# A change to a kernel

A Trainium2 kernel in Tile for eight cores. Each change is traced through the code before it is run; then its result is given, and at the end why.

## The inputs

From the reference program:

~~~python
kernel_name = 'mk_conv_attn_hybrid_d2_conv_nhwc384_r4_f24f1f'
~~~

The reference program's inputs, by name, type and shape, before any split over the cores:

~~~text
x: bfloat16 [32, 16, 16, 96]
L0_conv_w_qkv: bfloat16 [96, 288]
L0_conv_b_qkv: bfloat16 [288]
L0_conv_w_proj: bfloat16 [96, 96]
L0_conv_b_proj: bfloat16 [96]
L1_attn_qkv_w: bfloat16 [96, 288]
L1_attn_qkv_b: bfloat16 [288]
L1_attn_proj_w: bfloat16 [96, 96]
L1_attn_proj_b: bfloat16 [96]
L1_attn_lambda_k1: bfloat16 [12, 8]
L1_attn_lambda_v1: bfloat16 [12, 8]
L1_attn_lambda_k2: bfloat16 [12, 8]
L1_attn_lambda_v2: bfloat16 [12, 8]
L1_ffn_gate_w: bfloat16 [96, 4]
L1_ffn_gate_b: bfloat16 [4]
L1_ffn_w1: bfloat16 [4, 96, 384]
L1_ffn_b1: bfloat16 [4, 384]
L1_ffn_w2: bfloat16 [4, 384, 96]
L1_ffn_b2: bfloat16 [4, 96]
~~~

## The kernel

This version passes the check below.

~~~python
import math
from contextlib import ExitStack
import numpy as np
import ml_dtypes
import concourse.bass as bass
import concourse.tile as tile
from concourse import mybir
from concourse.libnrt import ArmIdentity
from concourse.kernels.custom_comms.operand import get_peer_info
F32 = mybir.dt.float32
BF16 = mybir.dt.bfloat16
I32 = mybir.dt.int32
AF = mybir.ActivationFunctionType
OP = mybir.AluOpType
AX = mybir.AxisListType
PSUM = bass.MemoryType.PSUM
C = 96
NH = 12
HD = 8
NE = 4
HID = 384
SCALE = HD ** -0.5
LAMBDA_INIT = 0.8 - 0.6 * math.exp(-0.3 * (2 - 1))
_PA = {ArmIdentity(k, n=128).logical: ArmIdentity(k, n=128).pa for k in range(128)}
NCH = 2
T = 512
WARM = (0, 0, 0)
LIMIT = 1e30
ONE2 = 1.0019378662109375
def input_shard_spec():
    return {"x": (("core_a", "core_b", "hbm"), None, None, None)}
def _consts():
    f = np.zeros((128, 96 * 3 + 4 + 24), np.float32)
    i = np.arange(96)
    same = (i[:, None] // HD) == (i[None, :] // HD)
    d = (i[:, None] % HD).astype(np.float64) - (i[None, :] % HD)
    f[:96, 0:96] = np.where(same, np.exp(-(d ** 2) / (2 * 0.5 ** 2)), 0.0)
    f[:96, 96:192] = same
    f[:96, 192:288] = np.where((i[:, None] // 3) == (i[None, :] // 3), -1.0 / 768.0, 0.0)
    for hh in range(4):
        f[:96, 288 + hh] = ((i // HD) % 4) == hh
    f[:24, 292:316] = -np.eye(24)
    b = np.zeros((128, 128 * 3 + 2), np.float32)
    b[:, 0:128] = np.eye(128)
    for im in range(2):
        for w in range(2):
            for r in range(8):
                for u in range(2):
                    for hh in range(2):
                        p = ((im * 16 + w * 8 + r) * 2 + u) * 2 + hh
                        q = ((im * 2 + w) * 2 + u) * 16 + r * 2 + hh
                        b[p, 128 + q] = 1.0
    for w in range(2):
        for j in range(4):
            for rh in range(16):
                b[w * 64 + j * 16 + rh, 256 + j * 32 + w * 16 + rh] = 1.0
    b[0:64, 384] = 1.0
    b[64:128, 385] = 1.0
    return f, b.astype(ml_dtypes.bfloat16)
def kernel(tc, ins, outs):
    nc = tc.nc
    out = outs[0]
    fc_np, bc_np = _consts()
    fc_d = nc.inline_tensor(fc_np, name="fconst")
    bc_d = nc.inline_tensor(bc_np, name="bconst")
    with ExitStack() as es:
        cst = es.enter_context(tc.tile_pool(name="cst", bufs=1))
        wk = es.enter_context(tc.tile_pool(name="wk", bufs=1))
        x_tm = [wk.tile([128, 4, C], BF16, name=f"x_tm{c}") for c in range(NCH)]
        xv = ins["x"].rearrange("(c i) h (w j) d -> c (i h w) (j d)", c=NCH, j=4)
        nc.sync.dma_start(out=x_tm[0][:].rearrange("p j c -> p (j c)"), in_=xv[0])
        nc.scalar.dma_start(out=x_tm[1][:].rearrange("p j c -> p (j c)"), in_=xv[1])
        bc = cst.tile([128, 386], BF16, name="bc")
        nc.sync.dma_start(out=bc[:], in_=bc_d[:, :])
        ident, permx, permo, ind = bc[:, 0:128], bc[:, 128:256], bc[:, 256:384], bc[:, 384:386]
        fc = cst.tile([128, 316], F32, name="fc")
        nc.scalar.dma_start(out=fc[:], in_=fc_d[:, :])
        gmask, bones, ggrp = fc[0:96, 0:96], fc[0:96, 96:192], fc[0:96, 192:288]
        hmask, selm = fc[0:96, 288:292], fc[0:24, 292:316]
        nc.scalar.preload_act_table_set("natural_log_exp_and_others")
        wq0 = cst.tile([96, 288], BF16, name="wq0")
        nc.sync.dma_start(out=wq0[:], in_=ins["L0_conv_w_qkv"][:, :])
        ws = [cst.tile([97, 2, 288], BF16, name=f"ws{c}") for c in range(NCH)]
        for c in range(NCH):
            nc.gpsimd.dma_start(out=ws[c][96:97], in_=ins["L0_conv_b_qkv"][None, None, :].broadcast_to([1, 2, 288]))
        wp0 = cst.tile([97, 96], BF16, name="wp0")
        nc.sync.dma_start(out=wp0[0:96, :], in_=ins["L0_conv_w_proj"][:, :])
        nc.sync.dma_start(out=wp0[96:97, :], in_=ins["L0_conv_b_proj"][None, :])
        lqkv = cst.tile([97, 288], BF16, name="lqkv")
        nc.sync.dma_start(out=lqkv[0:96, :], in_=ins["L1_attn_qkv_w"][:, :])
        nc.sync.dma_start(out=lqkv[96:97, :], in_=ins["L1_attn_qkv_b"][None, :])
        lam = cst.tile([96, 4], BF16, name="lam")
        wp1 = cst.tile([96, 96], BF16, name="wp1")
        t1 = [cst.tile([97, 2, 96], BF16, name=f"t1{c}") for c in range(NCH)]
        gw = cst.tile([97, NE], BF16, name="gw")
        w1 = cst.tile([97, NE, HID], BF16, name="w1")
        w2 = cst.tile([128, NE * 3, C], BF16, name="w2")
        b2blk = cst.tile([16, 4, C], BF16, name="b2blk")
        eps = cst.tile([128, 1], F32, name="eps")
        ones = cst.tile([128, 64], BF16, name="ones")
        vflat = [wk.tile([128, 4 * NH * 18], BF16, name=f"vbd{c}") for c in range(NCH)]
        vbd = [t[:].rearrange("p (g h u e) -> p g h u e", g=4, h=NH, u=2) for t in vflat]
        xn = [wk.tile([97, T], BF16, name=f"xn{c}") for c in range(NCH)]
        oT = [wk.tile([97, 4, 128], BF16, name=f"oT{c}") for c in range(NCH)]
        xaT = [wk.tile([97, 4, 128], BF16, name=f"xaT{c}") for c in range(NCH)]
        xfT = [wk.tile([97, 4, 128], BF16, name=f"xfT{c}") for c in range(NCH)]
        qa = [wk.tile([97, 4, 128], BF16, name=f"qa{c}") for c in range(NCH)]
        nc.vector.memset(eps[:], 1e-5)
        mhalf = cst.tile([128, 4], F32, name="mhalf")
        nc.vector.memset(mhalf[:], -0.5)
        ebase = cst.tile([128, 4, NE], F32, name="ebase")
        nc.vector.memset(ebase[:], math.e)
        wtile = cst.tile([128, 256], BF16, name="wtile")
        nc.vector.memset(wtile[:].bitcast(F32), ONE2)
        def one_row(eng, t):
            eng.memset(t.bitcast(F32), ONE2)
        one_row(nc.vector, ones[:])
        for c in range(NCH):
            one_row(nc.vector, xn[c][96:97, :])
        for c in range(NCH):
            nc.vector.memset(vflat[c][:].bitcast(F32), 0.0)
            for u in range(2):
                nc.vector.memset(vbd[c][u * 64:(u + 1) * 64, :, :, u, 8:9], 1.0)
        for t in (oT[0], xaT[0], oT[1], xaT[1], qa[0], qa[1], xfT[0], xfT[1]):
            one_row(nc.gpsimd, t[96:97].rearrange("p j t -> p (j t)"))
        for k, nme in enumerate(("k1", "v1", "k2", "v2")):
            nc.sync.dma_start(out=lam[:, k:k + 1], in_=ins["L1_attn_lambda_" + nme].rearrange("h (d o) -> (h d) o", o=1))
        nc.sync.dma_start(out=wp1[:], in_=ins["L1_attn_proj_w"][:, :])
        for c in range(NCH):
            nc.gpsimd.dma_start(out=t1[c][96:97], in_=ins["L1_attn_proj_b"][None, None, :].broadcast_to([1, 2, 96]))
        nc.sync.dma_start(out=gw[0:96, :], in_=ins["L1_ffn_gate_w"][:, :])
        nc.sync.dma_start(out=gw[96:97, :], in_=ins["L1_ffn_gate_b"][None, :])
        nc.sync.dma_start(out=w1[0:96, :, :], in_=ins["L1_ffn_w1"].rearrange("e d h -> d e h"))
        nc.gpsimd.dma_start(out=w1[96:97, :, :], in_=ins["L1_ffn_b1"][None, :, :])
        nc.gpsimd.dma_start(out=w2[:], in_=ins["L1_ffn_w2"].rearrange("e h d -> (e h) d").rearrange("(n p) d -> p n d", p=128))
        nc.gpsimd.memset(b2blk[:], 0.0)
        for j in range(4):
            nc.gpsimd.dma_start(out=b2blk[j * 4:(j + 1) * 4, j, :], in_=ins["L1_ffn_b2"][:, :])
        gm = cst.tile([96, 96], F32, name="gm")
        rcs = wk.tile([128, 4, NH, 2], F32, name="rcs")
        x2s = [wk.tile([128, 4, C], F32, name=f"x2_{c}") for c in range(NCH)]
        qT = [wk.tile([96, T], BF16, name=f"qT{c}") for c in range(NCH)]
        kT = [wk.tile([96, T], BF16, name=f"kT{c}") for c in range(NCH)]
        qx = [wk.tile([96, 4, T], BF16, name=f"qx{c}") for c in range(NCH)]
        sc = [wk.tile([128, 4, NE], F32, name=f"sc{c}") for c in range(NCH)]
        vare = wk.tile([128, 4], F32, name="vare")
        ge = [wk.tile([128, 4, NE], F32, name=f"ge{c}") for c in range(NCH)]
        gates = [wk.tile([128, 4, NE], F32, name=f"gt{c}") for c in range(NCH)]
        def setup(mm):
            lprod = cst.tile([96, 2], F32, name="lprod")
            nc.gpsimd.tensor_tensor(out=lprod[:], in0=lam[:, 0:4:2], in1=lam[:, 1:4:2], op=OP.mult)
            ps = mm()
            nc.tensor.matmul(ps[0:96, 0:2], lhsT=bones, rhs=lprod[:], start=True, stop=True)
            lexp = cst.tile([96, 2], F32, name="lexp")
            nc.scalar.activation(lexp[:], ps[0:96, 0:2], AF.Exp)
            lsc = cst.tile([96, 1], F32, name="lsc")
            nc.gpsimd.tensor_tensor(out=lsc[:], in0=lexp[:, 0:1], in1=lexp[:, 1:2], op=OP.subtract)
            nc.gpsimd.tensor_scalar(out=lsc[:], in0=lsc[:], scalar1=-SCALE, scalar2=SCALE * (1.0 - LAMBDA_INIT), op0=OP.mult, op1=OP.add)
            nc.gpsimd.tensor_scalar(out=gm[:], in0=gmask, scalar1=lsc[:, 0:1], scalar2=None, op0=OP.mult)
        def layernorm(src, c, nm, xT, mm, sl, late=False):
            st = wk.tile([128, 4, 6], F32, name=f"{nm}st{c}{sl}")
            mv = wk.tile([128, 4, 2], F32, name=f"{nm}mv{c}{sl}")
            for j in range(4):
                nc.vector.bn_stats(st[:, j, :], src[j])
            for j in range(4):
                nc.vector.bn_aggr(mv[:, j, :], st[:, j, :])
            rs = wk.tile([128, 4], F32, name=f"{nm}rs{c}{sl}")
            if late:
                nc.vector.tensor_scalar(out=vare[:], in0=mv[:, :, 1], scalar1=1e-5, scalar2=None, op0=OP.add)
                nc.gpsimd.tensor_tensor(out=rs[:], in0=vare[:], in1=mhalf[:], op=OP.pow)
            else:
                yield
                nc.scalar.activation(rs[:], mv[:, :, 1], AF.Ln, bias=eps[:, 0:1])
                nc.scalar.activation(rs[:], rs[:], AF.Exp, scale=-0.5)
            yield
            if not late:
                nb = wk.tile([128, 2], F32, name=f"{nm}nb{c}{sl}")
                nc.vector.scalar_tensor_tensor(out=nb[:], in0=mv[:, 2:4, 0], scalar=-1.0, in1=rs[:, 2:4], op0=OP.mult, op1=OP.mult)
            xh = [wk.tile([128, C], BF16, name=f"{nm}xh{c}{j}{sl}") for j in range(4)]
            pt = [mm(BF16) for _ in range(2)]
            for j in ((0, 1, 2, 3) if late else (0, 2, 1, 3)):
                if j < 2 or late:
                    nc.vector.tensor_scalar(out=xh[j][:], in0=src[j], scalar1=mv[:, j, 0:1], scalar2=rs[:, j:j + 1],
                                            op0=OP.subtract, op1=OP.mult)
                else:
                    nc.scalar.activation(xh[j][:], src[j], AF.Identity, bias=nb[:, j - 2:j - 1], scale=rs[:, j:j + 1])
            for j in range(4):
                nc.tensor.transpose(pt[j // 2][0:96, (j % 2) * 128:(j % 2 + 1) * 128], xh[j][:], ident)
            yield
            for half in range(2):
                o_ = xT[0:96, half * 2:half * 2 + 2, :].rearrange("p j t -> p (j t)")
                if half == 0 or late:
                    nc.vector.tensor_copy(out=o_, in_=pt[half][0:96, 0:256])
                else:
                    nc.scalar.copy(out=o_, in_=pt[half][0:96, 0:256])
            yield
        def prep(c, mm):
            x = x_tm[c]
            xsq = wk.tile([128, 4, C], BF16, name=f"xsq{c}")
            nc.scalar.activation(xsq[:, 0:2], x[:, 0:2], AF.Square)
            nc.vector.tensor_tensor(out=xsq[:, 2:4], in0=x[:, 2:4], in1=x[:, 2:4], op=OP.mult)
            pst = mm()
            for j in range(4):
                nc.tensor.matmul(pst[0:96, 0:2], lhsT=x[:, j, :], rhs=ind, start=(j == 0), stop=(j == 3))
            for j in range(4):
                nc.tensor.matmul(pst[0:96, 2:4], lhsT=xsq[:, j, :], rhs=ind, start=(j == 0), stop=(j == 3))
            sst = wk.tile([96, 4], F32, name=f"sst{c}")
            nc.vector.tensor_copy(out=sst[:], in_=pst[0:96, 0:4])
            yield
            pg = pst[0:96, 8:12]
            nc.tensor.matmul(pg, lhsT=ggrp, rhs=sst[:], start=True, stop=True)
            pt = mm(BF16)
            for j in range(4):
                nc.tensor.transpose(pt[0:96, j * 128:(j + 1) * 128], x[:, j, :], permx)
            gg = wk.tile([96, 4], F32, name=f"gg{c}")
            nc.vector.tensor_copy(out=gg[:], in_=pg)
            gv = wk.tile([96, 2], F32, name=f"gv{c}")
            for i in range(2):
                nc.vector.scalar_tensor_tensor(out=gv[:, i:i + 1], in0=gg[:, i:i + 1], scalar=gg[:, i:i + 1], in1=gg[:, 2 + i:3 + i], op0=OP.mult, op1=OP.add)
            nc.vector.tensor_scalar(out=gv[:], in0=gv[:], scalar1=0.0, scalar2=-1e-5, op0=OP.min, op1=OP.add)
            yield
            grs = wk.tile([96, 2], F32, name=f"grs{c}")
            ptv = pt[0:96, 0:512].rearrange("q (j i v h) -> q i v j h", j=4, i=2, v=4)
            xo = [xn[c][0:96, i * 256:(i + 1) * 256].rearrange("q (v j h) -> q v j h", v=4, j=4) for i in range(2)]
            nc.scalar.activation(xo[0], ptv[:, 0], AF.Identity, bias=gg[:, 0:1])
            nc.scalar.activation(grs[:], gv[:], AF.Ln, scale=-1.0)
            nc.scalar.activation(grs[:], grs[:], AF.Exp, scale=-0.5)
            nc.scalar.activation(xo[1], ptv[:, 1], AF.Identity, bias=gg[:, 1:2])
            yield
            pq, pk = [], []
            for i in range(2):
                nc.vector.tensor_scalar(out=ws[c][0:96, i, :], in0=wq0[:], scalar1=grs[:, i:i + 1], scalar2=None, op0=OP.mult)
            for i in range(2):
                xi = xn[c][:, i * 256:(i + 1) * 256]
                pq.append(mm())
                nc.tensor.matmul(pq[i][0:96, 0:256], lhsT=ws[c][:, i, 0:96], rhs=xi, start=True, stop=True)
                pk.append(mm())
                nc.tensor.matmul(pk[i][0:96, 0:256], lhsT=ws[c][:, i, 96:192], rhs=xi, start=True, stop=True)
            pv = mm()
            for i in range(2):
                for w in range(2):
                    nc.tensor.matmul(pv[:, (i * 2 + w) * 96:(i * 2 + w + 1) * 96], lhsT=xn[c][:, i * 256 + w * 128:i * 256 + (w + 1) * 128],
                                     rhs=ws[c][:, i, 192:288], start=True, stop=True)
            yield
            for i in range(2):
                cols = slice(i * 256, (i + 1) * 256)
                nc.scalar.activation(qT[c][:, cols], pq[i][0:96, 0:256], AF.Copy, scale=SCALE)
                nc.scalar.copy(out=kT[c][:, cols], in_=pk[i][0:96, 0:256])
                for hh in range(4):
                    eng = nc.gpsimd if hh == 3 else nc.vector
                    eng.tensor_scalar(out=qx[c][:, hh, cols], in0=qT[c][:, cols], scalar1=hmask[:, hh:hh + 1], scalar2=None, op0=OP.mult)
                yield
            for u in range(2):
                o_ = vbd[c][u * 64:(u + 1) * 64, :, :, u, 0:8]
                i_ = pv[u * 64:(u + 1) * 64, 0:384].rearrange("p (g h d) -> p g h d", g=4, h=NH)
                nc.vector.tensor_copy(out=o_, in_=i_)
            yield
        def win(i, fn):
            for w in range(2):
                for u in range(2):
                    fn(u, w, i * 256 + (w * 2 + u) * 64)
        def rowmax(c, i, mm):
            kx = wk.tile([96, 4, 256], BF16, name=f"kx{c}{i}")
            for hh in range(4):
                nc.vector.tensor_scalar(out=kx[:, hh, :], in0=kT[c][:, i * 256:(i + 1) * 256], scalar1=hmask[:, hh:hh + 1], scalar2=None, op0=OP.mult)
            mrow = wk.tile([24, 24, 128], BF16, name=f"mrow{c}{i}")
            mx = wk.tile([128, 3, 8], BF16, name=f"mx{c}{i}")
            for g in range(3):
                s = mm()
                win(i, lambda u, w, t0: nc.tensor.matmul(
                    s[u * 64:(u + 1) * 64, w * 256:(w + 1) * 256], lhsT=qT[c][g * 32:(g + 1) * 32, t0:t0 + 64],
                    rhs=kx[g * 32:(g + 1) * 32, :, t0 - i * 256:t0 - i * 256 + 64], start=True, stop=True))
                nc.vector.tensor_reduce(mx[:, g, :], s[:].rearrange("p (h s) -> p h s", s=64), axis=AX.X, op=OP.max)
            pm = mm(BF16)
            nc.tensor.transpose(pm[0:24, 0:128], mx[:].rearrange("p g h -> p (g h)"), ident)
            mT = wk.tile([24, 128], BF16, name=f"mT{c}{i}")
            nc.vector.tensor_copy(out=mT[:], in_=pm[0:24, 0:128])
            for k in range(24):
                nc.vector.tensor_scalar(out=mrow[:, k, :], in0=mT[:], scalar1=selm[:, k:k + 1], scalar2=None, op0=OP.mult)
            return mrow
        def scores(c, i, mm, sl=""):
            mrow = rowmax(c, i, mm) if sl else None
            p = wk.tile([128, 3, 2, 4, 64], BF16, name=f"p{c}{i}{sl}")
            for g in range(3):
                s = mm()
                win(i, lambda u, w, t0: nc.tensor.matmul(
                    s[u * 64:(u + 1) * 64, w * 256:(w + 1) * 256], lhsT=kT[c][g * 32:(g + 1) * 32, t0:t0 + 64],
                    rhs=qx[c][g * 32:(g + 1) * 32, :, t0:t0 + 64], start=True, stop=not sl))
                if sl:
                    for u in range(2):
                        nc.tensor.matmul(s[u * 64:(u + 1) * 64, :], lhsT=ones[0:24, 0:64],
                                         rhs=mrow[:, g * 8:(g + 1) * 8, u * 64:(u + 1) * 64], start=False, stop=True)
                nc.scalar.activation(p[:, g].rearrange("p w h t -> p (w h t)"), s[:], AF.Exp)
            return p
        def values(c, i, p, mm, sl=""):
            po = mm()
            for h in range(NH):
                for w in range(2):
                    nc.tensor.matmul(po[w * 64:(w + 1) * 64, h * 18:h * 18 + 18], lhsT=p[:, h // 4, w, h % 4, :],
                                     rhs=vbd[c][:, i * 2 + w, h, :, :], start=True, stop=True)
            pov = po[:, 0:216].rearrange("p (h u e) -> p h u e", u=2, e=9)
            rc = rcs[:, c * 2 + i]
            nc.vector.reciprocal(rc, pov[:, :, :, 8])
            o = [wk.tile([128, C], BF16, name=f"o{c}{i}{u}{sl}") for u in range(2)]
            for u in range(2):
                nc.vector.tensor_tensor(out=o[u][:].rearrange("p (h d) -> p h d", d=8), in0=pov[:, :, u, 0:8],
                                        in1=rc[:, :, u:u + 1].broadcast_to([128, NH, 8]), op=OP.mult)
            yield
            pt = mm(BF16)
            for u in range(2):
                nc.tensor.transpose(pt[0:96, u * 128:(u + 1) * 128], o[u][:], permo)
            o_ = oT[c][0:96, :, i * 64:(i + 1) * 64].rearrange("q j (r u h) -> q j r u h", u=2, h=2)
            i_ = pt[0:96, 0:256].rearrange("q (u j r h) -> q j r u h", u=2, j=4, h=2)
            nc.vector.tensor_copy(out=o_, in_=i_)
            yield
        def proj(c, out_j, stop):
            x = x_tm[c]
            for ps, js in out_j:
                nc.tensor.matmul(ps[:, 0:len(js) * 96], lhsT=ident, rhs=x[:, js[0]:js[-1] + 1, :].rearrange("p j c -> p (j c)"), start=True, stop=False)
                for k, j in enumerate(js):
                    nc.tensor.matmul(ps[:, k * 96:(k + 1) * 96], lhsT=oT[c][:, j, :], rhs=wp0[:], start=False, stop=stop and j == js[-1])
        fk = [wk.tile([128, 4, 192], BF16, name=f"fk{c}") for c in range(NCH)]
        def tail_a(c, mm, sl=""):
            px = [mm(), mm()]
            proj(c, [(px[0], (0, 1)), (px[1], (2, 3))], True)
            xT = xaT[c]
            yield from layernorm([px[j // 2][:, (j % 2) * 96:(j % 2 + 1) * 96] for j in range(4)], c, "a", xT, mm, sl)
            pkv = [mm() for _ in range(2)]
            ex = [wk.tile([128, 384], BF16, name=f"ex{c}{half}{sl}") for half in range(2)]
            for half in range(2):
                for jj in range(2):
                    nc.tensor.matmul(pkv[half][:, jj * 192:(jj + 1) * 192], lhsT=xT[:, half * 2 + jj, :], rhs=lqkv[:, 96:288], start=True, stop=True)
                nc.scalar.activation(ex[half][:], pkv[half][:, 0:384], AF.Exp)
            pq = mm()
            nc.tensor.matmul(pq[0:96, :], lhsT=lqkv[:, 0:96], rhs=xT[:].rearrange("p j t -> p (j t)"), start=True, stop=True)
            yield
            nc.scalar.copy(out=qa[c][0:96].rearrange("p j t -> p (j t)"), in_=pq[0:96, :])
            for half in range(2):
                nc.vector.tensor_scalar(out=ex[half][:], in0=ex[half][:], scalar1=1.0, scalar2=None, op0=OP.min)
                nc.vector.scalar_tensor_tensor(out=fk[c][:, half * 2:half * 2 + 2, :].rearrange("p j n -> p (j n)"), in0=pkv[half][:, 0:384],
                                               scalar=0.0, in1=ex[half][:], op0=OP.max, op1=OP.add)
            yield
        def tail_b(c, mm, sl="", late=False):
            px = [mm()] if late else [mm(), mm()]
            split = [(px[0], (0, 1, 2, 3))] if late else [(px[0], (0, 1)), (px[1], (2, 3))]
            src = [b[:, k * 96:(k + 1) * 96] for b, js in split for k in range(len(js))]
            proj(c, split, False)
            ag = wk.tile([96, 2, 96], BF16, name=f"ag{c}{sl}")
            for i in range(2):
                pa = mm()
                for j in range(4):
                    nc.tensor.matmul(pa[0:96, 0:96], lhsT=fk[c][i * 64:(i + 1) * 64, j, 96:192], rhs=fk[c][i * 64:(i + 1) * 64, j, 0:96],
                                     start=(j == 0), stop=(j == 3))
                nc.vector.tensor_tensor(out=ag[:, i, :], in0=pa[0:96, 0:96], in1=gm[:], op=OP.mult)
            yield
            pt1 = mm()
            for i in range(2):
                nc.tensor.matmul(pt1[0:96, i * 96:(i + 1) * 96], lhsT=ag[:, i, :], rhs=wp1[:], start=True, stop=True)
            t1o = t1[c][0:96].rearrange("p i n -> p (i n)")
            if late:
                nc.vector.tensor_copy(out=t1o, in_=pt1[0:96, 0:192])
            else:
                nc.scalar.copy(out=t1o, in_=pt1[0:96, 0:192])
            yield
            for b, js in split:
                for j in js:
                    for i in range(2):
                        nc.tensor.matmul(src[j][i * 64:(i + 1) * 64, :], lhsT=qa[c][:, j, i * 64:(i + 1) * 64],
                                         rhs=t1[c][:, i, :], start=False, stop=(j == js[-1]))
            yield from layernorm(src, c, "f", xfT[c], mm, sl, late)
            for b, js in split:
                x2h = x2s[c][:, js[0]:js[-1] + 1, :].rearrange("p j c -> p (j c)")
                if late:
                    nc.vector.tensor_copy(out=x2h, in_=b[:, 0:len(js) * 96])
                else:
                    nc.scalar.copy(out=x2h, in_=b[:, 0:len(js) * 96])
            pgt = mm()
            for j in range(4):
                nc.tensor.matmul(pgt[:, j * 4:(j + 1) * 4], lhsT=xfT[c][:, j, :], rhs=gw[:], start=True, stop=True)
            pg_ = pgt[:, 0:16].rearrange("p (j e) -> p j e", e=NE)
            mx = wk.tile([128, 4, 1], F32, name=f"mxg{c}{sl}")
            nc.vector.tensor_reduce(mx[:], pg_, axis=AX.X, op=OP.max)
            nc.vector.tensor_tensor(out=sc[c][:], in0=pg_, in1=mx[:].broadcast_to([128, 4, NE]), op=OP.subtract)
            nc.gpsimd.tensor_tensor(out=ge[c][:], in0=ebase[:], in1=sc[c][:], op=OP.pow)
            yield
        def gate(c, ytile):
            s_, g_ = sc[c], ge[c]
            rank = wk.tile([128, 4, 4], F32, name=f"rank{c}")
            cmp = wk.tile([128, 4, 4, 4], F32, name=f"cmp{c}")
            nc.gpsimd.memset(cmp[:], 0.0)
            for e in range(NE):
                if e > 0:
                    nc.vector.tensor_tensor(out=cmp[:, :, e, 0:e], in0=s_[:, :, 0:e], in1=s_[:, :, e:e + 1].broadcast_to([128, 4, e]), op=OP.is_ge)
                if e < NE - 1:
                    nc.vector.tensor_tensor(out=cmp[:, :, e, e + 1:4], in0=s_[:, :, e + 1:4], in1=s_[:, :, e:e + 1].broadcast_to([128, 4, 3 - e]), op=OP.is_gt)
            nc.vector.tensor_reduce(rank[:], cmp[:], axis=AX.X, op=OP.add)
            gk = wk.tile([128, 4, 4], F32, name=f"gk{c}")
            nc.vector.scalar_tensor_tensor(out=gk[:], in0=rank[:], scalar=2.0, in1=g_[:], op0=OP.is_lt, op1=OP.mult)
            zs = wk.tile([128, 4, 2], F32, name=f"zs{c}")
            nc.vector.tensor_reduce(zs[:, :, 0:1], g_[:], axis=AX.X, op=OP.add)
            nc.vector.tensor_reduce(zs[:, :, 1:2], gk[:], axis=AX.X, op=OP.add)
            den = wk.tile([128, 4, 1], F32, name=f"den{c}")
            nc.vector.scalar_tensor_tensor(out=den[:, :, 0], in0=zs[:, :, 0], scalar=1e-9, in1=zs[:, :, 1], op0=OP.mult, op1=OP.add)
            nc.vector.reciprocal(den[:], den[:])
            nc.vector.tensor_tensor(out=gates[c][:], in0=gk[:], in1=den[:].broadcast_to([128, 4, 4]), op=OP.mult)
            gb = wk.tile([128, 16], BF16, name=f"gb{c}")
            nc.gpsimd.tensor_copy(out=gb[:], in_=gates[c][:].rearrange("p j e -> p (j e)"))
            pgT = ytile(BF16)
            nc.tensor.transpose(pgT[0:16, 0:128], gb[:], ident)
            gT = wk.tile([16, 128], BF16, name=f"gT{c}")
            nc.vector.tensor_copy(out=gT[:], in_=pgT[0:16, 0:128])
            pgb = ytile(F32)
            nc.tensor.matmul(pgb[:, 0:384], lhsT=gT[:], rhs=b2blk[:].rearrange("p j c -> p (j c)"), start=True, stop=True)
            x2 = x2s[c][:].rearrange("p j c -> p (j c)")
            nc.vector.tensor_tensor(out=x2, in0=pgb[:, 0:384], in1=x2, op=OP.add)
        ORDERED = {mybir.EngineType.PE, mybir.EngineType.Activation, mybir.EngineType.DVE}
        def step(*gens):
            for g in gens:
                next(g, None)
        def drain(g):
            for _ in g:
                pass
        recv = wk.tile([128, 8, NCH, 384], BF16, name="recv")
        mine = [wk.tile([128, 4, C], BF16, name=f"mine{c}") for c in range(NCH)]
        with ExitStack() as st:
            p1 = st.enter_context(tc.tile_pool(name="p1", bufs=4, space=PSUM, reuse_waits="tile"))
            early = st.enter_context(ExitStack())
            p2 = early.enter_context(tc.tile_pool(name="p2", bufs=3, space=PSUM, reuse_waits="tile"))
            wp = early.enter_context(tc.tile_pool(name="wp", bufs=1, space=PSUM))
            wps = wp.tile([128, 512], F32, name="wps")
            turn = [0]
            def m1(dt=F32):
                return p1.tile([128, 512 if dt == F32 else 1024], dt, name="m1")
            def mm(dt=F32):
                turn[0] += 1
                return m1(dt) if turn[0] % 2 else p2.tile([128, 512 if dt == F32 else 1024], dt, name="m2")
            def warm(n):
                for _ in range(n):
                    nc.tensor.matmul(wps[:], lhsT=ident, rhs=bc[:, 0:256].rearrange("p (o n) -> p o n", o=1).broadcast_to([128, 2, 256]), start=True, stop=True)
            A, B = prep(0, mm), prep(1, mm)
            P, V = {}, {}
            drain(A)
            for i in range(2):
                P[i] = scores(0, i, mm)
                drain(values(0, i, P[i], mm))
            drain(tail_a(0, mm))
            drain(B)
            for i in range(2):
                P[i] = scores(1, i, mm)
                drain(values(1, i, P[i], mm))
            setup(mm)
            good = wk.tile([128, 2, 96], BF16, name="good")
            rf = rcs[:].rearrange("p k h u -> p (k h u)")
            nc.gpsimd.tensor_scalar(out=good[:, 0, :], in0=rf, scalar1=LIMIT, scalar2=None, op0=OP.is_le)
            nc.gpsimd.tensor_scalar(out=good[:, 1, :], in0=rf, scalar1=1.0 / LIMIT, scalar2=None, op0=OP.is_ge)
            pb = mm()
            nc.tensor.matmul(pb[0:1, 0:192], lhsT=ones[:, 0:1], rhs=good[:].rearrange("p n k -> p (n k)"), start=True, stop=True)
            flag = wk.tile([1, 1], I32, name="flag")
            with nc.allow_low_precision("a flag"):
                nc.vector.tensor_reduce(flag[:], pb[0:1, 0:192], axis=AX.X, op=OP.min)
            rv = nc.values_load(flag[0:1, 0:1], min_val=0, max_val=128, skip_runtime_bounds_check_because="a count of partitions")
            drain(tail_b(0, mm))
            drain(tail_a(1, mm))
            with tc.If(rv < 128, preferred_fallthrough_block=False):
                for c in range(NCH):
                    for i in range(2):
                        drain(values(c, i, scores(c, i, mm, "s"), mm, "s"))
                drain(tail_a(0, mm, "s"))
                drain(tail_b(0, mm, "s"))
                drain(tail_a(1, mm, "s"))
            early.close()
            st.enter_context(tc.manual_schedule(engines=ORDERED))
            big = st.enter_context(tc.tile_pool(name="big", bufs=2, space=PSUM, reuse_waits="tile"))
            hs = {}
            acc = {c: x2s[c] for c in range(NCH)}
            def hidden(c, q, e):
                hp = big.tile([128, 4, 256], F32, name="big")
                for k in range(3):
                    nc.tensor.matmul(hp[:, k, :], lhsT=w1[:, e, k * 128:(k + 1) * 128], rhs=xfT[c][:, q * 2:q * 2 + 2, :].rearrange("p j t -> p (j t)"),
                                     start=True, stop=True)
                h = hs[c, q, e] = wk.tile([128, 3, 256], BF16, tag="h", bufs=5, name="h")
                nc.scalar.activation(h[:], hp[:, 0:3, :], AF.Gelu)
            def combine(c, q, e):
                h, py = hs[c, q, e], m1()
                x2 = x2s[c][:, q * 2:q * 2 + 2, :]
                dst = mine[c][:, q * 2:q * 2 + 2, :] if e == NE - 1 else x2
                for j in range(2):
                    for k in range(3):
                        nc.tensor.matmul(py[:, j * 96:(j + 1) * 96], lhsT=h[:, k, j * 128:(j + 1) * 128], rhs=w2[:, e * 3 + k, :],
                                         start=(k == 0), stop=(k == 2))
                g = gates[c][:, q * 2:q * 2 + 2, e:e + 1]
                if c == 0:
                    yg = wk.tile([128, 2, C], F32, tag="yg", bufs=3, name="yg")
                    nc.vector.tensor_tensor(out=yg[:], in0=py[:, 0:192].rearrange("p (j d) -> p j d", j=2), in1=g.broadcast_to([128, 2, C]), op=OP.mult)
                    nc.gpsimd.tensor_tensor(out=dst, in0=x2, in1=yg[:], op=OP.add)
                else:
                    for j in range(2):
                        nc.vector.scalar_tensor_tensor(out=dst[:, j], in0=py[:, j * 96:(j + 1) * 96], scalar=g[:, j],
                                                       in1=x2[:, j], op0=OP.mult, op1=OP.add)
            order = [(c, q, e) for c in range(NCH) for q in range(2) for e in range(NE)]
            B2 = tail_b(1, m1, late=True)
            LAG = 3
            for k in range(len(order) + LAG):
                if k < len(order):
                    hidden(*order[k])
                if k == 0:
                    step(B2)
                    gate(0, m1)
                if 1 <= k < 8:
                    step(B2)
                if k == 8:
                    gate(1, m1)
                if k >= LAG:
                    combine(*order[k - LAG])
        ov = out.rearrange("(r c i) h (w j) d -> c (i h w) r (j d)", r=8, c=NCH, j=4)
        pieces = [(0, slice(0, 384)), (1, slice(0, 192)), (1, slice(192, 384))]
        with tc.collective(replica_groups=[list(range(8))], shared_outs=[recv[:]], sems=len(pieces)) as cc:
            for arm in tc.SwitchCoreId([mybir.EngineType.Pool, mybir.EngineType.SP], n=128):
                rank = arm.logical % 8
                root = arm.logical - rank
                if rank == 0:
                    cc.wait_entry_barrier(synchronizes=[recv[:]])
                    for k, (c, cols) in enumerate(pieces):
                        cc.wait_inc(cc.sems[k], sum(_inc(root + r, root) for r in range(1, 8)), acquire=[recv[:, 1:8, c, cols]])
                        nc.sync.dma_start(out=ov[c, :, 0, cols], in_=mine[c][:].rearrange("p j c -> p (j c)")[:, cols])
                        nc.sync.dma_start(out=ov[c, :, 1:8, cols], in_=recv[:, 1:8, c, cols])
                else:
                    peer = get_peer_info(_PA[arm.logical], _PA[root])
                    for k, (c, cols) in enumerate(pieces):
                        cc.remote_dma(recv[:, rank, c, cols], mine[c][:].rearrange("p j c -> p (j c)")[:, cols], remote_sem=cc.sems[k],
                                      pid=peer.peer_pid, routing_id=peer.peer_routing_id, dma_engine_mask=peer.peer_dma_mask)
def _inc(src, dst):
    return bin(get_peer_info(_PA[src], _PA[dst]).peer_dma_mask).count("1")
~~~

## The check

Each version is built for the chip and then run in the instruction-level simulator with its race detector on. The run must end, and the outputs must be finite and agree with the reference within bounds. A version can fail by a data race, a semaphore race, a deadlock, NaN or inf, wrong values, a read of memory that it has not written, or a refusal by the build. The simulator fills memory that was never written with NaN and refuses most reads of bytes that still belong to an earlier tile. Tile gives a tile its slot at its first write; tiles of one tag take their slots in the order in which the code first writes them, while other ready work may be reordered; a deadlock over slots is found when the kernel is built.

## Change 1, to the kernel above

~~~diff
--- before.py
+++ after.py
@@ -24,9 +24,220 @@
 _PA = {ArmIdentity(k, n=128).logical: ArmIdentity(k, n=128).pa for k in range(128)}
 NCH = 2
 T = 512
-WARM = (0, 0, 0)
+TRIES = 30
+LOG = True
 LIMIT = 1e30
 ONE2 = 1.0019378662109375
+class Lazy:
+    def __init__(self, root=None, ops=(), alloc=None, pool=None):
+        self.root, self.ops, self.alloc, self.pool, self.real = root or self, ops, alloc, pool, None
+    def __getitem__(self, k):
+        return Lazy(self.root, self.ops + (("__getitem__", (k,), {}),))
+    def rearrange(self, *a, **k):
+        return Lazy(self.root, self.ops + (("rearrange", a, k),))
+    def broadcast_to(self, *a):
+        return Lazy(self.root, self.ops + (("broadcast_to", a, {}),))
+    def resolve(self):
+        r = self.root
+        if r.real is None:
+            r.real = r.alloc()
+        v = r.real
+        for name, a, k in self.ops:
+            v = getattr(v, name)(*a, **k)
+        return v
+class Op:
+    pass
+ENG_LAT = {"tensor": 200, "scalar": 170, "vector": 130, "gpsimd": 160}
+def _size(ap):
+    n = 1
+    for d in ap.shape[1:]:
+        n *= d
+    return n
+def _mask(ap):
+    dims = list(ap.ap)
+    row = dims[0][0]
+    offs = [ap.offset % row]
+    for st, n in dims[1:-1]:
+        offs = [o + st * i for o in offs for i in range(n)] if st else offs
+    st, n = dims[-1] if len(dims) > 1 else (1, 1)
+    m = 0
+    for o in offs:
+        if st in (0, 1):
+            m |= ((1 << (n if st else 1)) - 1) << o
+        else:
+            for i in range(n):
+                m |= 1 << (o + st * i)
+    p0 = ap.offset // row
+    return p0, p0 + dims[0][1], m
+def _cost(eng, name, out, ins, kw, views):
+    big = [_size(v) for v in views] or [1]
+    if eng == "tensor":
+        rhs = kw.get("rhs")
+        if name == "transpose":
+            return 128 * 0.5 + 8
+        n = _size(rhs)
+        return n * 0.5 * (4 if rhs.dtype == F32 else 1) + 8
+    n = _size(out) if not isinstance(out, Lazy) else max(big)
+    psum = any(isinstance(v, Lazy) for v in ins)
+    if eng == "scalar":
+        return n * 0.833 + 52 + 60 * (hasattr(kw.get("scale"), "ap") + hasattr(kw.get("bias"), "ap"))
+    if eng == "gpsimd":
+        return 350 + 160 * n if kw.get("op") == OP.pow else 200 + 1.2 * n
+    if name == "bn_stats":
+        return 165
+    if name == "bn_aggr":
+        return 75
+    if name == "reciprocal":
+        return 60 + 6.5 * n
+    if name == "tensor_reduce":
+        return 85 if not isinstance(ins[0], Lazy) else 150
+    if name == "scalar_tensor_tensor":
+        return 70 + 1.04 * n + (60 if hasattr(kw.get("scalar"), "ap") and n > 8 else 0)
+    if psum or out.dtype == F32:
+        return 65 + 1.04 * n + (120 if kw.get("scalar2") is not None and n > 8 else 0) - (0.54 * n if name == "tensor_copy" and n == 256 else 0)
+    return 65 + 0.52 * n
+class Recorder:
+    def __init__(self, nc):
+        self.nc, self.ops, self.on = nc, [], False
+        for e in ("tensor", "vector", "scalar", "gpsimd"):
+            setattr(self, e, EngineProxy(self, e))
+    def __getattr__(self, k):
+        return getattr(self.nc, k)
+    def add(self, eng, name, a, kw, prio=0):
+        op = Op()
+        op.eng, op.name, op.a, op.kw, op.prio = eng, name, a, kw, prio
+        outs_, ins_ = [], []
+        for i, v in enumerate(a):
+            if isinstance(v, Lazy) or hasattr(v, "ap"):
+                (outs_ if i == 0 else ins_).append(v)
+        for k, v in kw.items():
+            if isinstance(v, Lazy) or hasattr(v, "ap"):
+                (outs_ if k == "out" else ins_).append(v)
+        views = [v for v in outs_ + ins_ if not isinstance(v, Lazy)]
+        op.dur = _cost(eng, name, outs_[0], ins_, kw, views) if outs_ else 1283
+        op.w = [(v.root, None) if isinstance(v, Lazy) else (v.name, _mask(v)) for v in outs_]
+        op.r = [(v.root, None) if isinstance(v, Lazy) else (v.name, _mask(v)) for v in ins_]
+        op.tiles = [t for t, m in op.w + op.r if m is None]
+        if eng == "tensor" and name == "matmul" and not kw.get("start"):
+            op.acc = True
+        self.ops.append(op)
+        return op
+    def deps(self):
+        hist = {}
+        for i, op in enumerate(self.ops):
+            op.i, op.pre = i, set()
+            for acc, isw in [(x, False) for x in op.r] + [(x, True) for x in op.w]:
+                t, m = acc
+                for j, m2, w2 in hist.get(t, ()):
+                    if j == i or not (isw or w2):
+                        continue
+                    if m is None:
+                        op.pre.add(j)
+                    elif m[0] < m2[1] and m2[0] < m[1] and m[2] & m2[2]:
+                        op.pre.add(j)
+            for acc, isw in [(x, False) for x in op.r] + [(x, True) for x in op.w]:
+                hist.setdefault(acc[0], []).append((i, acc[1], isw))
+            op.succ = []
+        for op in self.ops:
+            for j in op.pre:
+                self.ops[j].succ.append(op.i)
+    def schedule(self, avail, ready, caps, rng=None, noise=0.0):
+        ops = self.ops
+        n = len(ops)
+        pri = [0.0] * n
+        for op in reversed(ops):
+            best = op.prio
+            for s in op.succ:
+                lat = 0 if op.eng == ops[s].eng == "tensor" else ENG_LAT[op.eng]
+                best = max(best, pri[s] + lat)
+            pri[op.i] = best + op.dur
+        if rng is not None:
+            key = [p + noise * rng.standard_normal() for p in pri]
+        else:
+            key = pri
+        left = [len(op.pre) for op in ops]
+        uses = {}
+        for op in ops:
+            for t in set(op.tiles):
+                uses.setdefault(t, [0, 0.0])[0] += 1
+        free = {k: [0.0] * v for k, v in caps.items()}
+        live = set()
+        eng_t = dict(avail)
+        at = [0.0] * n
+        for op in ops:
+            at[op.i] = max([ready.get(t, 0.0) for t, m in op.r if m is not None] or [0.0])
+        cand = [op.i for op in ops if left[op.i] == 0]
+        order = []
+        start = [0.0] * n
+        while cand:
+            best = None
+            for i in cand:
+                op = ops[i]
+                t = max(at[i], eng_t[op.eng])
+                ok = True
+                for x in op.tiles:
+                    if x not in live:
+                        f = free[x.pool]
+                        if not f:
+                            ok = False
+                        else:
+                            t = max(t, min(f))
+                if not ok:
+                    continue
+                k = (t - 0.02 * key[i], -key[i])
+                if best is None or k < best[0]:
+                    best = (k, i, t)
+            if best is None:
+                return None
+            _, i, t = best
+            op = ops[i]
+            cand.remove(i)
+            start[i] = t
+            end = t + op.dur
+            eng_t[op.eng] = end
+            for x in set(op.tiles):
+                if x not in live:
+                    live.add(x)
+                    f = free[x.pool]
+                    f.remove(min(f))
+                u = uses[x]
+                u[0] -= 1
+                u[1] = max(u[1], end)
+                if u[0] == 0:
+                    free[x.pool].append(u[1] + 150)
+            order.append(i)
+            for s in op.succ:
+                so = ops[s]
+                lat = 0 if op.eng == so.eng == "tensor" else ENG_LAT[op.eng]
+                at[s] = max(at[s], end + lat)
+                left[s] -= 1
+                if left[s] == 0:
+                    cand.append(s)
+        if len(order) < n:
+            return None
+        score = max(start[i] + ops[i].dur + ops[i].prio for i in range(n))
+        return score, sorted(range(n), key=lambda i: (start[i], i)), start, eng_t
+    def best(self, avail, ready, caps, tries, seed=1):
+        self.deps()
+        res = self.schedule(avail, ready, caps)
+        rng = np.random.default_rng(seed)
+        for k in range(tries):
+            r = self.schedule(avail, ready, caps, rng, 200.0 * (1 + k % 8))
+            if r is not None and (res is None or r[0] < res[0]):
+                res = r
+        return res
+    def emit(self, i):
+        op = self.ops[i]
+        real = lambda v: v.resolve() if isinstance(v, Lazy) else v
+        getattr(getattr(self.nc, op.eng), op.name)(*[real(v) for v in op.a], **{k: real(v) for k, v in op.kw.items()})
+class EngineProxy:
+    def __init__(self, rec, eng):
+        self.rec, self.eng = rec, eng
+    def __getattr__(self, name):
+        real = getattr(getattr(self.rec.nc, self.eng), name)
+        if not self.rec.on or name in ("dma_start",):
+            return real
+        return lambda *a, **kw: self.rec.add(self.eng, name, a, kw)
 def input_shard_spec():
     return {"x": (("core_a", "core_b", "hbm"), None, None, None)}
 def _consts():
@@ -58,7 +269,7 @@
     b[64:128, 385] = 1.0
     return f, b.astype(ml_dtypes.bfloat16)
 def kernel(tc, ins, outs):
-    nc = tc.nc
+    nc = Recorder(tc.nc)
     out = outs[0]
     fc_np, bc_np = _consts()
     fc_d = nc.inline_tensor(fc_np, name="fconst")
@@ -413,7 +624,7 @@
             nc.tensor.matmul(pgb[:, 0:384], lhsT=gT[:], rhs=b2blk[:].rearrange("p j c -> p (j c)"), start=True, stop=True)
             x2 = x2s[c][:].rearrange("p j c -> p (j c)")
             nc.vector.tensor_tensor(out=x2, in0=pgb[:, 0:384], in1=x2, op=OP.add)
-        ORDERED = {mybir.EngineType.PE, mybir.EngineType.Activation, mybir.EngineType.DVE}
+        ORDERED = {mybir.EngineType.PE, mybir.EngineType.Activation, mybir.EngineType.DVE, mybir.EngineType.Pool}
         def step(*gens):
             for g in gens:
                 next(g, None)
@@ -423,32 +634,52 @@
         recv = wk.tile([128, 8, NCH, 384], BF16, name="recv")
         mine = [wk.tile([128, 4, C], BF16, name=f"mine{c}") for c in range(NCH)]
         with ExitStack() as st:
+            st.enter_context(tc.manual_schedule(engines=ORDERED))
             p1 = st.enter_context(tc.tile_pool(name="p1", bufs=4, space=PSUM, reuse_waits="tile"))
             early = st.enter_context(ExitStack())
             p2 = early.enter_context(tc.tile_pool(name="p2", bufs=3, space=PSUM, reuse_waits="tile"))
             wp = early.enter_context(tc.tile_pool(name="wp", bufs=1, space=PSUM))
             wps = wp.tile([128, 512], F32, name="wps")
-            turn = [0]
-            def m1(dt=F32):
-                return p1.tile([128, 512 if dt == F32 else 1024], dt, name="m1")
-            def mm(dt=F32):
-                turn[0] += 1
-                return m1(dt) if turn[0] % 2 else p2.tile([128, 512 if dt == F32 else 1024], dt, name="m2")
+            def bank(pool):
+                return pool.tile([128, 512], F32, name="bank")
+            def lazy(kind, alloc):
+                def get(dt=F32):
+                    def real():
+                        t = alloc()
+                        return t[:] if dt == F32 else t[:].bitcast(BF16)
+                    return Lazy(alloc=real, pool=kind)
+                return get
             def warm(n):
                 for _ in range(n):
-                    nc.tensor.matmul(wps[:], lhsT=ident, rhs=bc[:, 0:256].rearrange("p (o n) -> p o n", o=1).broadcast_to([128, 2, 256]), start=True, stop=True)
-            A, B = prep(0, mm), prep(1, mm)
-            P, V = {}, {}
-            drain(A)
-            for i in range(2):
-                P[i] = scores(0, i, mm)
-                drain(values(0, i, P[i], mm))
-            drain(tail_a(0, mm))
-            drain(B)
-            for i in range(2):
-                P[i] = scores(1, i, mm)
-                drain(values(1, i, P[i], mm))
+                    tc.nc.tensor.matmul(wps[:, 0:256], lhsT=ident, rhs=bc[:, 0:256], start=True, stop=True)
+            def run(sched, hooks=()):
+                score, order, start, eng_t = sched
+                hooks = sorted(hooks, key=lambda x: x[0])
+                pe = None
+                for i in order:
+                    while hooks and start[i] >= hooks[0][0]:
+                        hooks.pop(0)[1]()
+                    op = nc.ops[i]
+                    if op.eng == "tensor":
+                        if pe is not None and start[i] - pe > 250:
+                            warm(min(int((start[i] - pe - 100) / 130), 12))
+                        pe = start[i] + op.dur
+                    nc.emit(i)
+                for h in hooks:
+                    h[1]()
+                nc.ops = []
+            side = [0]
+            def either():
+                side[0] += 1
+                return bank((p1, p2)[0 if side[0] % 7 in (1, 3, 5, 0) else 1])
+            nc.on = True
+            mm = lazy("m", either)
+            drain(prep(0, mm))
+            drain(prep(1, mm))
             setup(mm)
+            for c in range(NCH):
+                for i in range(2):
+                    drain(values(c, i, scores(c, i, mm), mm))
             good = wk.tile([128, 2, 96], BF16, name="good")
             rf = rcs[:].rearrange("p k h u -> p (k h u)")
             nc.gpsimd.tensor_scalar(out=good[:, 0, :], in0=rf, scalar1=LIMIT, scalar2=None, op0=OP.is_le)
@@ -456,11 +687,38 @@
             pb = mm()
             nc.tensor.matmul(pb[0:1, 0:192], lhsT=ones[:, 0:1], rhs=good[:].rearrange("p n k -> p (n k)"), start=True, stop=True)
             flag = wk.tile([1, 1], I32, name="flag")
-            with nc.allow_low_precision("a flag"):
-                nc.vector.tensor_reduce(flag[:], pb[0:1, 0:192], axis=AX.X, op=OP.min)
-            rv = nc.values_load(flag[0:1, 0:1], min_val=0, max_val=128, skip_runtime_bounds_check_because="a count of partitions")
+            fop = nc.vector.tensor_reduce(flag[:], pb[0:1, 0:192], axis=AX.X, op=OP.min)
+            fop.prio = 5000
+            drain(tail_a(0, mm))
             drain(tail_b(0, mm))
+            n0 = len(nc.ops)
             drain(tail_a(1, mm))
+            for op in nc.ops:
+                if op.w and op.w[0][0] == xfT[0].name:
+                    op.prio = 11000
+                if op.w and op.w[0][0] in ("ex10_set",):
+                    op.prio = 12400
+            for op in nc.ops[n0:]:
+                if op.name == "activation" and op.kw.get("out") is None and op.a[2] == AF.Exp and op.dur > 200:
+                    op.prio = 12400
+                if op.w and op.w[0][0] == fk[1].name:
+                    op.prio = 9500
+            ready = {x_tm[0].name: 2800.0, x_tm[1].name: 3200.0, wq0.name: 3000.0, lqkv.name: 4000.0, wp1.name: 6500.0, lam.name: 6500.0, gw.name: 7000.0}
+            sched = nc.best({"tensor": 2800.0, "scalar": 2800.0, "vector": 2100.0, "gpsimd": 5500.0}, ready, {"m": 7}, TRIES)
+            if LOG:
+                print("SCHED region 1", sched[0], sched[3])
+            box = {}
+            def load():
+                box["rv"] = tc.nc.values_load(flag[0:1, 0:1], min_val=0, max_val=128, skip_runtime_bounds_check_because="a count of partitions")
+            with tc.nc.allow_low_precision("a flag"):
+                run(sched, [(max(sched[3].values()) - 2500, load)])
+            rv = box["rv"]
+            nc.on = False
+            turn = [0]
+            def mm(dt=F32):
+                turn[0] += 1
+                t = bank((p1, p2)[turn[0] % 2])[:]
+                return t if dt == F32 else t.bitcast(BF16)
             with tc.If(rv < 128, preferred_fallthrough_block=False):
                 for c in range(NCH):
                     for i in range(2):
@@ -469,16 +727,17 @@
                 drain(tail_b(0, mm, "s"))
                 drain(tail_a(1, mm, "s"))
             early.close()
-            st.enter_context(tc.manual_schedule(engines=ORDERED))
             big = st.enter_context(tc.tile_pool(name="big", bufs=2, space=PSUM, reuse_waits="tile"))
             hs = {}
-            acc = {c: x2s[c] for c in range(NCH)}
+            nc.on = True
+            m1 = lazy("m", lambda: bank(p1))
+            mbig = lazy("big", lambda: big.tile([128, 4, 256], F32, name="big"))
             def hidden(c, q, e):
-                hp = big.tile([128, 4, 256], F32, name="big")
+                hp = mbig()
                 for k in range(3):
                     nc.tensor.matmul(hp[:, k, :], lhsT=w1[:, e, k * 128:(k + 1) * 128], rhs=xfT[c][:, q * 2:q * 2 + 2, :].rearrange("p j t -> p (j t)"),
                                      start=True, stop=True)
-                h = hs[c, q, e] = wk.tile([128, 3, 256], BF16, tag="h", bufs=5, name="h")
+                h = hs[c, q, e] = wk.tile([128, 3, 256], BF16, name=f"h{c}{q}{e}")
                 nc.scalar.activation(h[:], hp[:, 0:3, :], AF.Gelu)
             def combine(c, q, e):
                 h, py = hs[c, q, e], m1()
@@ -490,28 +749,29 @@
                                          start=(k == 0), stop=(k == 2))
                 g = gates[c][:, q * 2:q * 2 + 2, e:e + 1]
                 if c == 0:
-                    yg = wk.tile([128, 2, C], F32, tag="yg", bufs=3, name="yg")
+                    yg = wk.tile([128, 2, C], F32, name=f"yg{q}{e}")
                     nc.vector.tensor_tensor(out=yg[:], in0=py[:, 0:192].rearrange("p (j d) -> p j d", j=2), in1=g.broadcast_to([128, 2, C]), op=OP.mult)
                     nc.gpsimd.tensor_tensor(out=dst, in0=x2, in1=yg[:], op=OP.add)
                 else:
                     for j in range(2):
                         nc.vector.scalar_tensor_tensor(out=dst[:, j], in0=py[:, j * 96:(j + 1) * 96], scalar=g[:, j],
                                                        in1=x2[:, j], op0=OP.mult, op1=OP.add)
-            order = [(c, q, e) for c in range(NCH) for q in range(2) for e in range(NE)]
-            B2 = tail_b(1, m1, late=True)
-            LAG = 3
-            for k in range(len(order) + LAG):
-                if k < len(order):
-                    hidden(*order[k])
-                if k == 0:
-                    step(B2)
-                    gate(0, m1)
-                if 1 <= k < 8:
-                    step(B2)
-                if k == 8:
-                    gate(1, m1)
-                if k >= LAG:
-                    combine(*order[k - LAG])
+            gate(0, m1)
+            drain(tail_b(1, m1, late=True))
+            gate(1, m1)
+            for c in range(NCH):
+                for q in range(2):
+                    for e in range(NE):
+                        hidden(c, q, e)
+                    for e in range(NE):
+                        combine(c, q, e)
+            t0 = sched[3]
+            sched = nc.best({"tensor": t0["tensor"] + 1500, "scalar": t0["scalar"] + 1700, "vector": t0["vector"] + 400, "gpsimd": t0["gpsimd"] + 400},
+                            {}, {"m": 4, "big": 2}, TRIES)
+            if LOG:
+                print("SCHED region 2", sched[0], sched[3])
+            run(sched)
+            nc.on = False
         ov = out.rearrange("(r c i) h (w j) d -> c (i h w) r (j d)", r=8, c=NCH, j=4)
         pieces = [(0, slice(0, 384)), (1, slice(0, 192)), (1, slice(192, 384))]
         with tc.collective(replica_groups=[list(range(8))], shared_outs=[recv[:]], sems=len(pieces)) as cc:
~~~

### Trace

**Step 1. Hunks in order.**
(a) `WARM` goes. `TRIES`, `LOG`, `Lazy`, `Op`, `_mask`, `_cost`, `Recorder` and `EngineProxy` arrive: a build-time list scheduler.
(b) `nc = Recorder(tc.nc)`.
(c) `ORDERED` gains Pool.
(d) `manual_schedule` is entered before `p1`. Banks are taken through `either()` from p1 (4) and p2 (3), and `wps` is now written by `warm`.
(e) Region 1 is recorded, reordered and emitted. `values_load` becomes a hook. The `If` body gets a plain `mm`.
(f) Region 2 is recorded with `m`=4 and `big`=2. The `h` and `yg` tiles become individual.

**Step 2. Does recording lose operands?** `add` takes positional 0 or `out=` as written and every other AP or Lazy as read. The positional forms are `activation(rs[:], mv...)`, `bn_stats(st, src)`, `bn_aggr(mv, st)`, `transpose(pt, xh, ident)`, `reciprocal(rc, pov)`, `tensor_reduce(mx, ...)`, `matmul(ps, lhsT=, rhs=)` and `memset(cmp[:], 0.0)`. In each the first operand is the output. Scalar pointers such as `scalar1=grs[...]`, `bias=gg[...]` and `scale=rs[...]` come in by keyword and count as reads. Nothing is lost.

**Step 3. Can the reorder break a dependence?** For SBUF, `_mask` gives the partition range and a bit set of element offsets. `rcs[:, k]` covers 24 of 192 columns, and `rf` covers all 192, so `good` follows all four reciprocals. A broadcast (step 0) sets one bit. No operand recorded is a bitcast SBUF view, so element units agree. For a Lazy tile `m is None`, so every pair with a write is ordered. Accumulation into `px` therefore keeps its sequence: identity matmul with start, then `oT`, then `t1`. The two `pst` groups also stay in sequence, so no `start=True` clears another open group's bits, the hazard that the Trainium skill's PSUM page describes. In `combine`, e=0,1,2 write x2 and e=3 reads it into `mine`; the mask overlap chains them. Emission follows `sorted(... (start[i], i))`, and a successor starts no earlier than its predecessor's end. Tile then derives semaphores from a valid sequential order.

**Step 4. Are dtype and banks right?** `bank` is [128,512] F32, which is 2 KiB. `t[:].bitcast(BF16)` gives [128,1024], the old BF16 shape. p1+p2+wp = 4+3+1 = 8 banks. After `early.close()`, `big` takes 2 × 4 KiB = 4 banks beside p1's 4. `wps[:, 0:256]` is one group within one bank and is never read; `ident` and `bc` come from the DMA at the top. This fits.

**Step 5. Slots in region 1.** The model has one pool of 7, while real slots are split by `side[0] % 7 in (1, 3, 5, 0)`. First trips, in a plausible order: pst0 p1, pst1 p2, pt0 p1, pt1 p2, pq p1, pk p2, pq p1 (side 7), then side 8 p1 again. Is there a moment when p1 is full and the model counts a free p2 bank? The rotation reproduces tile n−7's pool, which matches only when release is roughly first in, first out. So a PE write may wait longer than the model thinks.

That delay is a deadlock only if every holder in that pool needs an instruction ordered after the blocked write. `s`, `po`, `pq`, `pk`, `pv`, `pt`, `pa` and `pkv` need no further tile once written; their readers sit on other queues. `pst` needs the `pg` matmul, but that needs no new tile either. Only tail_b(0)'s two `px` need new tiles (`pa`, `pt1`) while held. With both in p1, two slots remain there; with both in p2, one remains. A closed cycle still requires the remaining slots to hold tiles half-written by PE, or readers queued behind blocked work. The actual order is produced by the search, so it cannot be derived from the text. This stays open as a risk.

**Step 6. Can the model itself return None?** The holders that need other tiles are two `px` of seven in region 1 and one late `px` of four in region 2, so a slot always comes back. In region 2, `big` and p1 are each one pool, matching the model exactly: a tile is taken after the release end plus 150, so start order is slot-safe.

**Step 7. The flag.** The hook fires at `max(sched[3].values()) - 2500`. Does the reduce precede it? From the last reciprocal, the flag path is two gpsimd compares (about 315 each), pb (104) and the reduce (150), plus latencies: about 1.3 µs. tail_a(1) after the same reciprocal runs the divide, transposes, projection, four bn_stats (660), four bn_aggr (300), Ln, Exp, xh, transposes, copy, matmuls, Exp and fk: well over 4 µs. tail_b(0)'s pow costs 350+160·16 = 2910 on gpsimd and can only push the maximum later. The flag is written first by a wide margin, and `tc.nc.allow_low_precision` encloses the emission of the I32 reduce.

**Step 8. The `If` body.** `nc.on = False`, so calls go straight through. `mm` alternates p2, p1. tail_a holds px (one per pool) and pt (one per pool). tail_b holds px (one per pool), with pa, pt1, pt and pgt passing through. The peak is about two per pool against 4 and 3, in code order, so the now-ordered Pool and other queues cannot block on a slot there.

**Step 9. Region 2 data.** `gate(0)` reads `sc[0]`, `ge[0]` and `x2s[0]` from region 1. tail_b(1) writes `xfT[1]`, and `hidden(1, ...)` reads it by name. `h` grows from 5 to 16 tiles of 1536 B, and `yg` from 3 to 8 of 768 B: about 20 KiB more. The large holders (p 24 KiB, mrow 24 KiB, recv 12 KiB, kx and qx 8 KiB each) leave ample room under the roughly 208 KiB that the Trainium skill's SBUF page gives as usable.

**Step 10. setup moved earlier.** `gm` is written from `lam` and `bones`; its reader `ag` comes later and is chained by name. `lsc` is updated in place on Pool, in order, under Tile's waits.

**Step 11. Weighing.** No data fault follows from the printed code. The one real risk is the split of seven model slots over two pools in step 5, which would appear as a slot deadlock at build. The riskiest new access is `values_load` of `flag` out of the reordered stream, and the `- 2500` margin against `fop` closes it. The forecast is a pass, with deadlock as the alternative.

Verdict before the run: it passes the check (chance of passing: 66 in 100).

### Result

The version deadlocked.

~~~text
concourse.bass_interp.DeadlockException: Deadlock detected!
Tile bank_355 (needed by I-356, InstMatmult from kernel.py::232) is waiting for a slot of tag 'bank' (without tag= or offset=, a tile's tag is its name) of pool 'p1' (bufs=4); all of that tag's slots are held by bank_300, bank_314, bank_321, bank_334.
If the tiles on a line above must be live at the same time, raise bufs= for their tag or give some of them another tag.
Core 0, ins I-358, InstActivation from kernel.py::232 deadlocked waiting for instruction I-356, InstMatmult from kernel.py::232 to complete in instruction I-358
Core 0, ins I-359, InstMatmult from kernel.py::654 deadlocked waiting for instruction I-356, InstMatmult from kernel.py::232 to start in instruction I-359
Core 0, ins I-360, InstMatmult from kernel.py::654 deadlocked waiting for instruction I-359, InstMatmult from kernel.py::654 to start in instruction I-360
Core 0, ins I-361, InstMatmult from kernel.py::654 deadlocked waiting for instruction I-360, InstMatmult from kernel.py::654 to start in instruction I-361
Core 0, ins I-363, InstMatmult from kernel.py::232 deadlocked waiting for instruction I-361, InstMatmult from kernel.py::654 to start in instruction I-363
Core 0, ins I-364, InstTensorScalarPtr from kernel.py::232 deadlocked waiting for instruction I-358, InstActivation from kernel.py::232 to complete in instruction I-364
Core 0, ins I-367, InstTensorCopy from kernel.py::232 deadlocked waiting for instruction I-
~~~

## Trying a fix

Step 5 named this. I-356 needs bank_355 from p1 while bank_300, bank_314, bank_321 and bank_334 hold its four slots: `either()` picks a side blindly, whereas the search counts seven interchangeable slots. The repair must carry each searched slot's side to allocation, leaving order alone.

~~~diff
--- before.py
+++ after.py
@@ -161,5 +161,6 @@
             for t in set(op.tiles):
                 uses.setdefault(t, [0, 0.0])[0] += 1
-        free = {k: [0.0] * v for k, v in caps.items()}
+        free = {k: [(0.0, s) for s in range(v)] for k, v in caps.items()}
+        held = {}
         live = set()
         eng_t = dict(avail)
@@ -182,5 +183,5 @@
                             ok = False
                         else:
-                            t = max(t, min(f))
+                            t = max(t, min(f)[0])
                 if not ok:
                     continue
@@ -200,10 +201,12 @@
                     live.add(x)
                     f = free[x.pool]
-                    f.remove(min(f))
+                    slot = min(f)
+                    f.remove(slot)
+                    held[x] = slot[1]
                 u = uses[x]
                 u[0] -= 1
                 u[1] = max(u[1], end)
                 if u[0] == 0:
-                    free[x.pool].append(u[1] + 150)
+                    free[x.pool].append((u[1] + 150, held[x]))
             order.append(i)
             for s in op.succ:
@@ -217,5 +220,5 @@
             return None
         score = max(start[i] + ops[i].dur + ops[i].prio for i in range(n))
-        return score, sorted(range(n), key=lambda i: (start[i], i)), start, eng_t
+        return score, sorted(range(n), key=lambda i: (start[i], i)), start, eng_t, held
     def best(self, avail, ready, caps, tries, seed=1):
         self.deps()
@@ -654,5 +657,5 @@
                     tc.nc.tensor.matmul(wps[:, 0:256], lhsT=ident, rhs=bc[:, 0:256], start=True, stop=True)
             def run(sched, hooks=()):
-                score, order, start, eng_t = sched
+                score, order, start, eng_t, held = sched
                 hooks = sorted(hooks, key=lambda x: x[0])
                 pe = None
@@ -665,4 +668,5 @@
                             warm(min(int((start[i] - pe - 100) / 130), 12))
                         pe = start[i] + op.dur
+                    side[0] = next((held[x] for x in op.tiles if x.real is None), 0)
                     nc.emit(i)
                 for h in hooks:
@@ -671,6 +675,5 @@
             side = [0]
             def either():
-                side[0] += 1
-                return bank((p1, p2)[0 if side[0] % 7 in (1, 3, 5, 0) else 1])
+                return bank(p1 if side[0] < 4 else p2)
             nc.on = True
             mm = lazy("m", either)
~~~

Slots 0 to 3 become p1 and 4 to 6 become p2. Each slot's next holder starts after its previous holder's last use plus 150, so emission keeps at most four and three tiles live. Release times still decide the search, so its order is unchanged, and space is unchanged. The remaining risk is a hidden second fault, such as the `- 2500` flag hook or a race in the reordered stream. Chance of passing: 80 in 100.

The patched version deadlocked.

~~~text
concourse.bass_interp.DeadlockException: Deadlock detected!
Core 0, ins I-1522, BassTilePoolBoundary (release boundary of pool wp) from kernel.py::732 deadlocked waiting for instruction I-1627, InstMatmult from kernel.py::657 to complete in instruction I-1522
Core 0, ins I-1522, BassTilePoolBoundary (release boundary of pool wp) from kernel.py::732 deadlocked waiting for instruction I-1628, InstMatmult from kernel.py::657 to complete in instruction I-1522
Core 0, ins I-1522, BassTilePoolBoundary (release boundary of pool wp) from 
~~~

### A second try, on top of the first

The slot message for bank_355 is gone: the first fault is cured, and another that it hid now shows. I-1522 is the release boundary of pool `wp`, which `early.close()` ends before region 2. It waits for matmuls I-1627 and I-1628, numbered later; the text after the third entry is cut. Both come from line 657, likely the matmul in `warm`, which writes `wps`, the only tile of `wp`. The second `run(sched)` still calls `warm` in PE gaps over 250, so the closed pool's release depends on later work, while `big`, opened after the close, needs that bank. The change set this off by putting `warm` inside `run`. After the close p1 and `big` fill eight banks, so no bank is left for `wps`. The repair keeps warming in region 1 and omits it in region 2. No other recorded operation names `wps` or p2 after the close.

~~~diff
--- before.py
+++ after.py
@@ -656,5 +656,5 @@
                 for _ in range(n):
                     tc.nc.tensor.matmul(wps[:, 0:256], lhsT=ident, rhs=bc[:, 0:256], start=True, stop=True)
-            def run(sched, hooks=()):
+            def run(sched, hooks=(), fill=True):
                 score, order, start, eng_t, held = sched
                 hooks = sorted(hooks, key=lambda x: x[0])
@@ -665,5 +665,5 @@
                     op = nc.ops[i]
                     if op.eng == "tensor":
-                        if pe is not None and start[i] - pe > 250:
+                        if fill and pe is not None and start[i] - pe > 250:
                             warm(min(int((start[i] - pe - 100) / 130), 12))
                         pe = start[i] + op.dur
@@ -774,5 +774,5 @@
             if LOG:
                 print("SCHED region 2", sched[0], sched[3])
-            run(sched)
+            run(sched, fill=False)
             nc.on = False
         ov = out.rearrange("(r c i) h (w j) d -> c (i h w) r (j d)", r=8, c=NCH, j=4)
~~~

Without the filler matmuls in region 2, every use of `wps` precedes `early.close()`, so the boundary can release and `big` can take its two 4 KiB slots beside p1's four banks. The filler results are never read, so values do not change, and no slot or space is added. Region 2 has one real pool per modelled pool. What remains is a third hidden fault in the flag hook, the `If` or region 2. Chance of passing: 80 in 100.

The patched version passed the check.

The pass confirms both patches: allocation by the searched slot removed the p1 block, and `fill=False` removed the `wp` boundary block. The second try's "likely the matmul in `warm`" is borne out: the first patch's hunk header puts that matmul at line 657, and silencing the call in region 2 was enough. The printed message shows only that the boundary waits for those matmuls; that they in turn stand behind work that needs the bank of `wp` is inferred from the code and the pass, since the later lines are cut. The fault is cured for the check; the patched version was not run on a chip. It gives up the filler matmuls of region 2, a part of the change, and keeps those of region 1.

## Why change 1 failed

Two rules decide the case. First, `f.remove(min(f))` kept no bank identity, so a tile that the search admitted because any of seven banks was free could be sent to a full pool. Under `manual_schedule(engines=ORDERED)` the engines keep the emitted order, and the block closes once at least one remaining use of each holder is stuck behind the waiting write. Before the change region 1 lay outside `manual_schedule`, so other ready work could be reordered round a waiting tile.

Second, a pool's release waits for every access to its tiles, including those that the code writes after the close. A use placed after the close, on an engine kept in order behind work that needs the pool's bank, closes a cycle. Before the change `warm` was defined but never called, so nothing wrote `wps`.

On a chip. The build stops while the instructions are being ordered, so no program exists and nothing reaches a chip.

The trace in hindsight. Step 5 found the right place for the first fault: "The model has one pool of 7, while real slots are split". It then weighed mainly the holders that require a new tile. Under `ORDERED` it is enough that a holder's next matmul comes after the blocked write in the PE queue, or that its last reader waits for such work or is queued behind an instruction that does. The step half stated this ("readers queued behind blocked work") and left it open as a risk, and step 11 gave a pass.

Nothing in the failing version ties `side[0]` to the release that the model granted. That much was visible before the run; the exact tile needs the search's output.

The second fault was missed. Step 4 counted eight banks before and after `early.close()` and ended with "This fits", but did not ask when `wps` is last written. The second `run(sched)` stands after the close and calls the same `warm`, which is visible in the text, although whether a gap exceeds 250 depends on the search. For the same reason step 11 is wrong to call the split of the seven slots "the one real risk".

The list of dependence-free holders in step 5 is too wide: `pa` is read with `gm`, which waits on the `ps` tile of `setup`, and the `pt` of `prep` is read with `gg`, which waits on `pst`. Nor is it true that only the two `px` of tail_b(0) can need new tiles while held: the first matmuls of `po` need only `p[:, 0]`, and its later ones need `p[:, 1]` and `p[:, 2]`, which come from two more `s` tiles.

Step 6 is right that in region 2 each model pool is one real pool. Its list of holders that need other tiles is too short in both regions: in region 2 a `py` of chunk 1 is read with `gates[1]` and `x2`, which wait on `pgt` and `pgb`. So "a slot always comes back" was not shown, though the search did return an order in both regions. Step 3 also miscounts `rcs`: it has 4 × 12 × 2 = 96 columns, so `rcs[:, k]` covers 24 of 96 and `rf` covers 96; the dependence it draws still holds.

To carry over. When a build-time scheduler counts slots of one pool but emission hands out tiles from several pools, check that each tile is taken from the pool in which the model freed a slot. With engines kept in emitted order, a full pool deadlocks when every holder still has a use that is stuck behind the blocked write. When a helper that writes a pool's tile moves into a shared function, check also that no call of it comes after that pool is closed.
